# Start-up path for the first pair: transposing, rotating and multiplying the layer-0 inputs through PSUM, with a separate first gather buffer

A Trainium2 kernel in raw Bass, reviewed for correctness before it was run.

## The reference

~~~python
import numpy as np
import jax
import jax.numpy as jnp
def _softmax(x, axis=-1):
    return jax.nn.softmax(x, axis=axis)
def _gelu(x):
    return jax.nn.gelu(x, approximate=True)
def _silu(x):
    return jax.nn.silu(x)
def _sigmoid(x):
    return jax.nn.sigmoid(x)
def _layernorm(x, axis=-1, eps=1e-05):
    m = jnp.mean(x, axis=axis, keepdims=True)
    v = jnp.var(x, axis=axis, keepdims=True)
    return (x - m) / jnp.sqrt(v + eps)
def _scatter_add(tgt, idx, src, axis=0):
    return tgt.at[idx].add(src)
def _segment_sum(src, seg, n):
    return jax.ops.segment_sum(src, seg, n)
kernel_name = 'mk_dlrm_tower_d1_rec_r8_e31aaa'
def setup_inputs(seed: int=0):
    np.random.seed(seed)
    _w = jnp.asarray
    def _rec_inputs():
        import jax
        import jax.numpy as jnp
        _tk = jax.random.key(seed)
        dense_ctx = jax.random.normal(jax.random.fold_in(_tk, 190), (512, 16), jnp.float32)
        ids = jnp.stack([jax.random.randint(jax.random.fold_in(_tk, 200 + f), (512,), 0, v, jnp.int32) for f, v in enumerate([125000, 12500, 125000, 125000, 125000, 1250, 1250, 1250, 1000, 1000, 1000, 12500, 1250, 125000, 1250, 125000, 1250, 125000, 125000, 1000, 1000, 1250, 12500, 1000, 12500, 12500, 1250, 125000, 12500, 1000, 12500, 1250])], axis=1)
        tbl_0 = 0.05 * jax.random.normal(jax.random.fold_in(_tk, 500 + 0), (125000, 16), jnp.float32)
        tbl_1 = 0.05 * jax.random.normal(jax.random.fold_in(_tk, 500 + 1), (12500, 16), jnp.float32)
        tbl_2 = 0.05 * jax.random.normal(jax.random.fold_in(_tk, 500 + 2), (125000, 16), jnp.float32)
        tbl_3 = 0.05 * jax.random.normal(jax.random.fold_in(_tk, 500 + 3), (125000, 16), jnp.float32)
        tbl_4 = 0.05 * jax.random.normal(jax.random.fold_in(_tk, 500 + 4), (125000, 16), jnp.float32)
        tbl_5 = 0.05 * jax.random.normal(jax.random.fold_in(_tk, 500 + 5), (1250, 16), jnp.float32)
        tbl_6 = 0.05 * jax.random.normal(jax.random.fold_in(_tk, 500 + 6), (1250, 16), jnp.float32)
        tbl_7 = 0.05 * jax.random.normal(jax.random.fold_in(_tk, 500 + 7), (1250, 16), jnp.float32)
        tbl_8 = 0.05 * jax.random.normal(jax.random.fold_in(_tk, 500 + 8), (1000, 16), jnp.float32)
        tbl_9 = 0.05 * jax.random.normal(jax.random.fold_in(_tk, 500 + 9), (1000, 16), jnp.float32)
        tbl_10 = 0.05 * jax.random.normal(jax.random.fold_in(_tk, 500 + 10), (1000, 16), jnp.float32)
        tbl_11 = 0.05 * jax.random.normal(jax.random.fold_in(_tk, 500 + 11), (12500, 16), jnp.float32)
        tbl_12 = 0.05 * jax.random.normal(jax.random.fold_in(_tk, 500 + 12), (1250, 16), jnp.float32)
        tbl_13 = 0.05 * jax.random.normal(jax.random.fold_in(_tk, 500 + 13), (125000, 16), jnp.float32)
        tbl_14 = 0.05 * jax.random.normal(jax.random.fold_in(_tk, 500 + 14), (1250, 16), jnp.float32)
        tbl_15 = 0.05 * jax.random.normal(jax.random.fold_in(_tk, 500 + 15), (125000, 16), jnp.float32)
        tbl_16 = 0.05 * jax.random.normal(jax.random.fold_in(_tk, 500 + 16), (1250, 16), jnp.float32)
        tbl_17 = 0.05 * jax.random.normal(jax.random.fold_in(_tk, 500 + 17), (125000, 16), jnp.float32)
        tbl_18 = 0.05 * jax.random.normal(jax.random.fold_in(_tk, 500 + 18), (125000, 16), jnp.float32)
        tbl_19 = 0.05 * jax.random.normal(jax.random.fold_in(_tk, 500 + 19), (1000, 16), jnp.float32)
        tbl_20 = 0.05 * jax.random.normal(jax.random.fold_in(_tk, 500 + 20), (1000, 16), jnp.float32)
        tbl_21 = 0.05 * jax.random.normal(jax.random.fold_in(_tk, 500 + 21), (1250, 16), jnp.float32)
        tbl_22 = 0.05 * jax.random.normal(jax.random.fold_in(_tk, 500 + 22), (12500, 16), jnp.float32)
        tbl_23 = 0.05 * jax.random.normal(jax.random.fold_in(_tk, 500 + 23), (1000, 16), jnp.float32)
        tbl_24 = 0.05 * jax.random.normal(jax.random.fold_in(_tk, 500 + 24), (12500, 16), jnp.float32)
        tbl_25 = 0.05 * jax.random.normal(jax.random.fold_in(_tk, 500 + 25), (12500, 16), jnp.float32)
        tbl_26 = 0.05 * jax.random.normal(jax.random.fold_in(_tk, 500 + 26), (1250, 16), jnp.float32)
        tbl_27 = 0.05 * jax.random.normal(jax.random.fold_in(_tk, 500 + 27), (125000, 16), jnp.float32)
        tbl_28 = 0.05 * jax.random.normal(jax.random.fold_in(_tk, 500 + 28), (12500, 16), jnp.float32)
        tbl_29 = 0.05 * jax.random.normal(jax.random.fold_in(_tk, 500 + 29), (1000, 16), jnp.float32)
        tbl_30 = 0.05 * jax.random.normal(jax.random.fold_in(_tk, 500 + 30), (12500, 16), jnp.float32)
        tbl_31 = 0.05 * jax.random.normal(jax.random.fold_in(_tk, 500 + 31), (1250, 16), jnp.float32)
        _rk = jax.random.fold_in(_tk, 7)
        W_top1 = 0.0693375 * jax.random.normal(jax.random.fold_in(_tk, 801), (208, 512), jnp.float32)
        W_top2 = 0.0441942 * jax.random.normal(jax.random.fold_in(_tk, 802), (512, 256), jnp.float32)
        W_top3 = 0.0625 * jax.random.normal(jax.random.fold_in(_tk, 803), (256, 1), jnp.float32)
        b_top1 = jnp.zeros((512,), jnp.float32)
        b_top2 = jnp.zeros((256,), jnp.float32)
        return (dense_ctx, ids, tbl_0, tbl_1, tbl_2, tbl_3, tbl_4, tbl_5, tbl_6, tbl_7, tbl_8, tbl_9, tbl_10, tbl_11, tbl_12, tbl_13, tbl_14, tbl_15, tbl_16, tbl_17, tbl_18, tbl_19, tbl_20, tbl_21, tbl_22, tbl_23, tbl_24, tbl_25, tbl_26, tbl_27, tbl_28, tbl_29, tbl_30, tbl_31, W_top1, b_top1, W_top2, b_top2, W_top3)
    dense_ctx, ids, tbl_0, tbl_1, tbl_2, tbl_3, tbl_4, tbl_5, tbl_6, tbl_7, tbl_8, tbl_9, tbl_10, tbl_11, tbl_12, tbl_13, tbl_14, tbl_15, tbl_16, tbl_17, tbl_18, tbl_19, tbl_20, tbl_21, tbl_22, tbl_23, tbl_24, tbl_25, tbl_26, tbl_27, tbl_28, tbl_29, tbl_30, tbl_31, W_top1, b_top1, W_top2, b_top2, W_top3 = _rec_inputs()
    def _L0_rec_setup():
        import jax, jax.numpy as jnp
        import numpy as np
        B, M, D = (2048, 32, 16)
        LAYERS = [64, 64, 64]
        key = jax.random.key(seed)
        ks = jax.random.split(key, 4)
        inp = {'embeddings': jax.random.normal(ks[0], (B, M, D), dtype=jnp.float32)}
        hk_1 = M
        for i, hk in enumerate(LAYERS):
            scale = (2.0 / (M * hk_1 + hk)) ** 0.5
            inp[f'W{i}'] = jax.random.normal(ks[i + 1], (M, hk_1, hk), dtype=jnp.float32) * scale
            hk_1 = hk
        return inp
    _L0_rec_all = _L0_rec_setup()
    _L0_rec_in = {k: v for k, v in _L0_rec_all.items() if k in ('W0', 'W1', 'W2')}
    del _L0_rec_all
    return {'dense_ctx': dense_ctx, 'ids': ids, 'tbl_0': tbl_0, 'tbl_1': tbl_1, 'tbl_2': tbl_2, 'tbl_3': tbl_3, 'tbl_4': tbl_4, 'tbl_5': tbl_5, 'tbl_6': tbl_6, 'tbl_7': tbl_7, 'tbl_8': tbl_8, 'tbl_9': tbl_9, 'tbl_10': tbl_10, 'tbl_11': tbl_11, 'tbl_12': tbl_12, 'tbl_13': tbl_13, 'tbl_14': tbl_14, 'tbl_15': tbl_15, 'tbl_16': tbl_16, 'tbl_17': tbl_17, 'tbl_18': tbl_18, 'tbl_19': tbl_19, 'tbl_20': tbl_20, 'tbl_21': tbl_21, 'tbl_22': tbl_22, 'tbl_23': tbl_23, 'tbl_24': tbl_24, 'tbl_25': tbl_25, 'tbl_26': tbl_26, 'tbl_27': tbl_27, 'tbl_28': tbl_28, 'tbl_29': tbl_29, 'tbl_30': tbl_30, 'tbl_31': tbl_31, 'W_top1': W_top1, 'b_top1': b_top1, 'W_top2': W_top2, 'b_top2': b_top2, 'W_top3': W_top3, 'L0_rec_W0': _L0_rec_in['W0'], 'L0_rec_W1': _L0_rec_in['W1'], 'L0_rec_W2': _L0_rec_in['W2']}
def reference(dense_ctx, ids, tbl_0, tbl_1, tbl_2, tbl_3, tbl_4, tbl_5, tbl_6, tbl_7, tbl_8, tbl_9, tbl_10, tbl_11, tbl_12, tbl_13, tbl_14, tbl_15, tbl_16, tbl_17, tbl_18, tbl_19, tbl_20, tbl_21, tbl_22, tbl_23, tbl_24, tbl_25, tbl_26, tbl_27, tbl_28, tbl_29, tbl_30, tbl_31, W_top1, b_top1, W_top2, b_top2, W_top3, L0_rec_W0, L0_rec_W1, L0_rec_W2):
    import jax
    import jax.numpy as jnp
    def _L0_rec_ref(embeddings, W0, W1, W2):
        import jax, jax.numpy as jnp
        import numpy as np
        B, M, D = (2048, 32, 16)
        LAYERS = [64, 64, 64]
        x0 = embeddings
        xk = x0
        outs = []
        for W in (W0, W1, W2):
            xk = jax.nn.relu(jnp.einsum('bmd,bhd,mhk->bkd', x0, xk, W))
            outs.append(jnp.sum(xk, axis=2))
        return jnp.concatenate(outs, axis=1)
    e = jnp.stack([tbl_0[ids[:, 0]], tbl_1[ids[:, 1]], tbl_2[ids[:, 2]], tbl_3[ids[:, 3]], tbl_4[ids[:, 4]], tbl_5[ids[:, 5]], tbl_6[ids[:, 6]], tbl_7[ids[:, 7]], tbl_8[ids[:, 8]], tbl_9[ids[:, 9]], tbl_10[ids[:, 10]], tbl_11[ids[:, 11]], tbl_12[ids[:, 12]], tbl_13[ids[:, 13]], tbl_14[ids[:, 14]], tbl_15[ids[:, 15]], tbl_16[ids[:, 16]], tbl_17[ids[:, 17]], tbl_18[ids[:, 18]], tbl_19[ids[:, 19]], tbl_20[ids[:, 20]], tbl_21[ids[:, 21]], tbl_22[ids[:, 22]], tbl_23[ids[:, 23]], tbl_24[ids[:, 24]], tbl_25[ids[:, 25]], tbl_26[ids[:, 26]], tbl_27[ids[:, 27]], tbl_28[ids[:, 28]], tbl_29[ids[:, 29]], tbl_30[ids[:, 30]], tbl_31[ids[:, 31]]], axis=1)
    z = _L0_rec_ref(e, L0_rec_W0, L0_rec_W1, L0_rec_W2)
    z = z.reshape(z.shape[0], -1)
    h = jnp.concatenate([z, dense_ctx], axis=1)
    h = jnp.maximum(h @ W_top1 + b_top1, 0.0)
    h = jnp.maximum(h @ W_top2 + b_top2, 0.0)
    y = h @ W_top3
    return y
_drawn_inputs = setup_inputs
def setup_inputs(seed=0):
    import zlib
    import numpy as np
    out = dict(_drawn_inputs(seed))
    spreads = {'b_top1': (0.0, 2.0), 'b_top2': (0.0, 0.8)}
    factors = {'tbl_0': 8.0,
     'tbl_1': 8.0,
     'tbl_2': 8.0,
     'tbl_3': 8.0,
     'tbl_4': 8.0,
     'tbl_5': 8.0,
     'tbl_6': 8.0,
     'tbl_7': 8.0,
     'tbl_8': 8.0,
     'tbl_9': 8.0,
     'tbl_10': 8.0,
     'tbl_11': 8.0,
     'tbl_12': 8.0,
     'tbl_13': 8.0,
     'tbl_14': 8.0,
     'tbl_15': 8.0,
     'tbl_16': 8.0,
     'tbl_17': 8.0,
     'tbl_18': 8.0,
     'tbl_19': 8.0,
     'tbl_20': 8.0,
     'tbl_21': 8.0,
     'tbl_22': 8.0,
     'tbl_23': 8.0,
     'tbl_24': 8.0,
     'tbl_25': 8.0,
     'tbl_26': 8.0,
     'tbl_27': 8.0,
     'tbl_28': 8.0,
     'tbl_29': 8.0,
     'tbl_30': 8.0,
     'tbl_31': 8.0,
     'L0_rec_W0': 3.652,
     'L0_rec_W1': 8.0,
     'L0_rec_W2': 8.0,
     'dense_ctx': 7.636}
    for name, (base, spread) in spreads.items():
        noise = np.random.default_rng([zlib.crc32(name.encode()), seed]).standard_normal(out[name].shape)
        drawn = base * np.exp(spread * noise) if base else spread * noise
        out[name] = jnp.asarray(drawn.astype(out[name].dtype))
    for name, factor in factors.items():
        out[name] = (out[name] * factor).astype(out[name].dtype)
    return out
~~~

## The kernel before

This version passed the check below.

~~~python
from contextlib import ExitStack
import numpy as np
import concourse.bass as bass
from concourse import mybir
F32 = mybir.dt.float32
I32 = mybir.dt.int32
ALU = mybir.AluOpType
ACT = mybir.ActivationFunctionType
P = 128
M = 32
D = 16
K = 64
TILE = 512
PAIR = 2 * TILE
DP = PAIR // P
NC = M * K // P
GC = 2
NG = NC // GC
LC = 4
NL = NC // LC
RING = 4
L2_ORDER = [*range(NG - LC // GC, NG), *range(NG - LC // GC)]
N0 = M // 8
HALF = M // 2
H1 = 512
H2 = 256
def build(nc, dense_t, ids, tables, w0_fwd, w0_bwd, w1, w2, w_top1, b_top1, w_top2, b_top2, w_top3, eye, y):
    B = ids.shape[0]
    NB = B // P
    NP = 2 * NB
    ND = dense_t.shape[0]
    C1 = H1 // P
    C2 = H2 // P
    NZ = 3
    x0_dram = nc.dram_tensor("x0_scratch", (NP, M, PAIR), F32, kind="Internal").ap()
    with ExitStack() as ctx:
        def sb(name, shape, dt=F32):
            return ctx.enter_context(nc.sbuf_tensor(name, shape, dt))
        def psum(name, shape):
            return ctx.enter_context(nc.psum_tensor(name, shape, F32))
        def sem(name):
            return ctx.enter_context(nc.semaphore(name))
        ids_sb = sb("ids_sb", [P, NB, M], I32)
        gath = sb("gath", [P, M * D])
        ident = sb("ident", [P, P])
        x0rep = [sb(f"x0rep{q}", [P, PAIR]) for q in range(2)]
        rot = sb("rot", [P, N0 + 1, PAIR])
        x0bc_own = [sb(f"x0bc_own{q}", [P, NC - LC, PAIR]) for q in range(2)]
        x0bc_shared = sb("x0bc_shared", [P, LC, PAIR])
        x2_sb = sb("x2_sb", [P, PAIR])
        ring = sb("ring", [P, RING, GC, PAIR])
        w0_sb = sb("w0_sb", [P, N0 + 1, K])
        w1_sb = sb("w1_sb", [P, NC, K])
        w2_sb = sb("w2_sb", [P, NC, K])
        wt1_sb = sb("wt1_sb", [P, NZ, H1])
        wt2_sb = sb("wt2_sb", [P, C1, H2])
        wt3_sb = sb("wt3_sb", [P, C2])
        bt1_sb = sb("bt1_sb", [P, C1])
        bt2_sb = sb("bt2_sb", [P, C2])
        relu_z = [sb(f"relu_z{l}", [P, TILE]) for l in range(NZ)]
        z = [sb(f"z{l}", [P, P]) for l in range(NZ)]
        h1 = relu_z[1][:].rearrange("p (c n) -> p c n", n=P)
        h2 = relu_z[2][:, 0:C2 * P].rearrange("p (c n) -> p c n", n=P)
        y_sb = sb("y_sb", [P, NB])
        dense_sb = rot[32:32 + ND, N0, 0:P]
        wdense_sb = rot[32:32 + ND, N0, TILE:TILE + H1]
        w0_bwd_sb = ring[:, 0, 0, 0:(N0 + 1) * K].rearrange("p (c k) -> p c k", k=K)
        acc = [psum(f"acc{n}", [P, TILE]) for n in range(2)]
        x1_ps = psum("x1_ps", [P, PAIR])
        x2_ps = psum("x2_ps", [P, PAIR])
        aux = psum("aux", [P, PAIR])
        ids_in = sem("ids_in")
        ident_in = sem("ident_in")
        w0_in = sem("w0_in")
        w0b_in = sem("w0b_in")
        w1_in = sem("w1_in")
        w2_in = sem("w2_in")
        mlp_in = sem("mlp_in")
        dense_in = sem("dense_in")
        w0_sym = sem("w0_sym")
        gathered = sem("gathered")
        transposed = sem("transposed")
        x0rows_ready = sem("x0rows_ready")
        x0rep_ready = sem("x0rep_ready")
        x0_stored = [sem(f"x0_stored{q}") for q in range(2)]
        rot_in = [sem(f"rot_in{n}") for n in range(2)]
        bc_in = [[sem(f"bc_in{q}_{g}") for g in range(NL)] for q in range(2)]
        p0_dve = sem("p0_dve")
        p0_pool = sem("p0_pool")
        p1_ready = sem("p1_ready")
        p2_dve = sem("p2_dve")
        p2_pool = sem("p2_pool")
        p0_used = sem("p0_used")
        p1_used = sem("p1_used")
        p2_used = sem("p2_used")
        x1_ready = sem("x1_ready")
        x2_ready = sem("x2_ready")
        x2_sb_ready = sem("x2_sb_ready")
        acc_read = sem("acc_read")
        z_step = sem("z_step")
        z_last = sem("z_last")
        z_added = [sem(f"z_added{l}") for l in range(NZ)]
        h1_mm = sem("h1_mm")
        h1_ready = sem("h1_ready")
        h2_mm = sem("h2_mm")
        h2_ready = sem("h2_ready")
        y_mm = sem("y_mm")
        y_ready = sem("y_ready")
        y_out = sem("y_out")
        P2_POOL = (1, 4)
        T_AT = (3, 7)
        P2_DVE = NG - len(P2_POOL)
        def p0_dve_done(pair, n):
            if isinstance(pair, int) and pair < 2:
                return 3 * pair + n
            return 2 * pair + 2 + n
        def x0_chunks(q, c, n):
            if c < NC - LC:
                return x0bc_own[q][:, c:c + n, :]
            return x0bc_shared[:, c - (NC - LC):c - (NC - LC) + n, :]
        block = ctx.enter_context(nc.Block())
        @block.sync
        def _(sp):
            SLOT = M * PAIR
            def store_x0(q, base, rows_ready):
                sp.wait_ge(x0rows_ready, rows_ready)
                dst = bass.AP(x0_dram.tensor, base, [[PAIR, M], [1, PAIR]])
                sp.dma_start(dst, x0rep[q][0:M, :]).then_inc(x0_stored[q], 16)
            def load_rot(q, rows_ready, used):
                sp.wait_ge(x0rows_ready, rows_ready)
                if used is not None:
                    sp.wait_ge(p0_used, used)
                for c in range(N0):
                    for jj in range(4):
                        sp.dma_start(rot[M * jj:M * jj + M, c, :],
                                     x0rep[q][4 * c + jj:4 * c + jj + M, :]).then_inc(rot_in[c // 2], 16)
                sp.dma_start(rot[0:HALF, N0, :], x0rep[q][HALF:M, :]).then_inc(rot_in[1], 16)
            def load_bc(q, g, base):
                for half in range(2):
                    src = bass.AP(x0_dram.tensor, base + (2 * LC * g + half) * PAIR,
                                  [[0, P // 2], [2 * PAIR, LC], [1, PAIR]])
                    sp.dma_start(x0_chunks(q, LC * g, LC)[64 * half:64 * half + 64, :, :],
                                 src).then_inc(bc_in[q][g], 16)
            def load_shared(pair):
                sp.wait_ge(p2_used, NL * (pair - 1) + 1)
                load_bc(pair % 2, NL - 1, pair * SLOT)
            def load_dense(col):
                sp.dma_start(dense_sb, dense_t[:, bass.ds(col, P)]).then_inc(dense_in, 16)
            def next_block(i):
                if i >= 1:
                    sp.wait_ge(h1_mm, i)
                load_dense(i * P)
                for q in range(2):
                    pair = 2 * i + q
                    if q == 0:
                        load_shared(pair + 1)
                        store_x0(q, (pair + 2) * SLOT, pair + 3)
                    load_rot(q, pair + 3, pair + 2)
                    if q == 1:
                        load_shared(pair + 1)
                    sp.wait_ge(x0_stored[q], 16 * (i + 2))
                    for g in range(NL - 1):
                        sp.wait_ge(p2_used, NL * pair + g + 2)
                        load_bc(q, g, (pair + 2) * SLOT)
                    if q == 0:
                        store_x0(1, (pair + 3) * SLOT, pair + 4)
            sp.dma_start(ids_sb[:], ids.rearrange("(t p) f -> p t f", p=P)).then_inc(ids_in, 16)
            sp.dma_start(ident[:], eye).then_inc(ident_in, 16)
            sp.dma_start(w0_sb[:], w0_fwd).then_inc(w0_in, 16)
            sp.dma_start(w0_bwd_sb, w0_bwd).then_inc(w0b_in, 16)
            sp.dma_start(w1_sb[:], w1.rearrange("(c a) h k -> (a h) c k", a=2)).then_inc(w1_in, 16)
            sp.dma_start(w2_sb[:], w2.rearrange("(c a) h k -> (a h) c k", a=2)).then_inc(w2_in, 16)
            for half in range(2):
                sp.dma_start(wt1_sb[64 * half:64 * half + 64, :, :],
                             w_top1[0:NZ * K, :].rearrange("(l k) n -> k l n", k=K)).then_inc(mlp_in, 16)
            sp.dma_start(wdense_sb, w_top1[NZ * K:NZ * K + ND, :]).then_inc(mlp_in, 16)
            sp.dma_start(wt2_sb[:], w_top2.rearrange("(c p) n -> p c n", p=P)).then_inc(mlp_in, 16)
            sp.dma_start(wt3_sb[:], w_top3).then_inc(mlp_in, 16)
            sp.dma_start(bt1_sb[:], b_top1).then_inc(mlp_in, 16)
            sp.dma_start(bt2_sb[:], b_top2).then_inc(mlp_in, 16)
            for q in range(2):
                store_x0(q, q * SLOT, q + 1)
                load_rot(q, q + 1, q or None)
                sp.wait_ge(x0_stored[q], 16)
                for g in range(NL - q):
                    load_bc(q, g, q * SLOT)
            for i in range(NB - 1):
                next_block(i)
            sp.wait_ge(h1_mm, NB - 1)
            load_dense((NB - 1) * P)
            load_shared(NP - 1)
        @block.gpsimd
        def _(pool):
            gathers = [(t, f) for t in range(NB) for f in range(M)]
            steps = [0]
            GATHERS = (4, 10, 6, 12)
            def gather(n):
                for t, f in gathers[:n]:
                    if f == 0 and t >= 1:
                        pool.wait_ge(transposed, 2 * t)
                    pool.indirect_dma_start(
                        out=gath[:, D * f:D * f + D], out_offset=None, in_=tables[f],
                        in_offset=bass.IndirectOffsetOnAxis(ap=ids_sb[:, t, f:f + 1], axis=0),
                    ).then_inc(gathered, 16)
                del gathers[:n]
            def add(out, a, b, then):
                nc.gpsimd.tensor_tensor(out, a, b, ALU.add).then_inc(then, 1)
            def sum_z(l, q, unit):
                r = relu_z[l]
                pool.wait_ge(acc_read, unit + 1)
                add(r[:, 0:256], r[:, 0:256], r[:, 256:512], z_step)
                steps[0] += 1
                pool.wait_ge(z_step, steps[0])
                if q == 0:
                    add(z[l][:], r[:, 0:128], r[:, 128:256], z_added[l])
                else:
                    add(r[:, 0:128], r[:, 0:128], r[:, 128:256], z_step)
                    steps[0] += 1
                    pool.wait_ge(z_step, steps[0])
                    add(z[l][:], z[l][:], r[:, 0:128], z_added[l])
            def half_chunk(pair):
                pool.wait_ge(x0rep_ready, pair + 1)
                pool.wait_ge(rot_in[1], 144 * (pair + 1))
                nc.gpsimd.tensor_tensor(rot[0:HALF, N0, :], x0rep[pair % 2][0:HALF, :], rot[0:HALF, N0, :],
                                        ALU.mult).then_inc(p0_pool, 1)
            def layer2(pair, g):
                pool.wait_ge(x2_sb_ready, pair + 1)
                pool.wait_ge(bc_in[pair % 2][g * GC // LC], 32 * (pair // 2 + 1))
                for c in range(GC * g, GC * g + GC):
                    chunk = x0_chunks(pair % 2, c, 1)[:, 0, :]
                    pool.wait_ge(p1_ready, NG * pair + g + 1)
                    nc.gpsimd.tensor_tensor(chunk, chunk, x2_sb[:], ALU.mult).then_inc(p2_pool, 1)
            pool.wait_ge(ids_in, 16)
            gather(M)
            gather(M)
            for p in range(NP):
                i, q = divmod(p, 2)
                if p >= 1:
                    sum_z(2, 1 - q, 3 * p)
                if 1 <= p < NP - 1 and q == 0:
                    half_chunk(p + 1)
                if q == 1:
                    sum_z(0, q, 3 * p - 1)
                    gather(GATHERS[1])
                    if 1 <= p < NP - 1:
                        half_chunk(p + 1)
                if p >= 2 and q == 0:
                    gather(GATHERS[3])
                if q == 1:
                    sum_z(1, q, 3 * p + 1)
                layer2(p, P2_POOL[0])
                if q == 0:
                    if i >= 1:
                        pool.wait_ge(h1_mm, i)
                    sum_z(0, q, 3 * p - 1 if p else 0)
                    sum_z(1, q, 3 * p + 1)
                layer2(p, P2_POOL[1])
                gather(GATHERS[0] if q == 0 else GATHERS[2])
        @block.scalar
        def _(act):
            def spread(bank, x_ps, ready):
                for t in range(2):
                    for half in range(2):
                        last = nc.scalar.activation(x_ps[64 * half:64 * half + 64, TILE * t:TILE * t + TILE],
                                                    bank[64 * t:64 * t + 64, :], ACT.Relu)
                last.then_inc(ready, 1)
            def spread_sb(bank, n):
                if not (isinstance(n, int) and n == 0):
                    act.wait_ge(p2_pool, GC * len(P2_POOL) * n)
                for t in range(2):
                    for half in range(2):
                        last = nc.scalar.activation(x2_sb[64 * half:64 * half + 64, TILE * t:TILE * t + TILE],
                                                    bank[64 * t:64 * t + 64, :], ACT.Relu)
                last.then_inc(x2_sb_ready, 1)
            def keep_z(bank, l):
                nc.scalar.activation(relu_z[l][:], bank[:], ACT.Relu).then_inc(acc_read, 1)
            def copy_x0(pair, q):
                act.wait_ge(transposed, pair + 1)
                for r, ready in enumerate((None, x0rows_ready, None, x0rep_ready)):
                    last = nc.scalar.activation(x0rep[q][M * r:M * r + M, :], aux[0:M, :], ACT.Copy)
                    if ready is not None:
                        last.then_inc(ready, 1)
            def finish_h1(block_, z1_added):
                act.wait_ge(h1_mm, block_ + 1)
                act.wait_ge(z_added[1], z1_added)
                for c in range(C1):
                    nc.scalar.activation(h1[:, c, :], aux[:, P * c:P * c + P], ACT.Relu,
                                         bias=bt1_sb[:, c:c + 1]).then_inc(h1_ready, 1)
            def finish_h2(block_, z2_added):
                act.wait_ge(h2_mm, block_ + 1)
                act.wait_ge(z_added[2], z2_added)
                for c in range(C2):
                    last = nc.scalar.activation(h2[:, c, :], aux[:, TILE + P * c:TILE + P * c + P], ACT.Relu,
                                                bias=bt2_sb[:, c:c + 1])
                last.then_inc(h2_ready, 1)
            def finish_y(block_):
                act.wait_ge(y_mm, block_ + 1)
                nc.scalar.activation(y_sb[:, bass.ds(block_, 1)], aux[:, TILE + 256:TILE + 257], ACT.Copy).then_inc(y_ready, 1)
                act.wait_ge(y_ready, block_ + 1)
                act.dma_start(y[bass.ds(block_ * P, P), :], y_sb[:, bass.ds(block_, 1)]).then_inc(y_out, 16)
            def two_pairs(i, first, last):
                for q in range(2):
                    p = 2 * i + q
                    bank, other = acc[(3 * q + 1) % 2], acc[(3 * q + 2) % 2]
                    act.wait_ge(p1_used, NG * (p + 1))
                    if not (first and q == 0):
                        act.wait_ge(p2_dve, P2_DVE * p)
                    spread(bank, x2_ps, x2_ready)
                    if not (first and q == 0):
                        act.wait_ge(z_added[1], p)
                    spread_sb(bank, p)
                    if q == 1 and not first:
                        act.wait_ge(h2_mm, i)
                    keep_z(bank, 1)
                    if q == 0 and not first:
                        finish_h1(i - 1, p + 1)
                    if q == 1 and not first:
                        finish_h2(i - 1, p)
                    if not (last and q == 1):
                        act.wait_ge(p0_used, p + 2)
                        act.wait_ge(p1_ready, NG * (p + 1))
                        spread(other, x1_ps, x1_ready)
                        act.wait_ge(z_added[0], p + 1)
                        keep_z(other, 0)
                    if q == 0 and not last:
                        for r in range(2):
                            act.wait_ge(p0_dve, p0_dve_done(p + r, 3 if first else 2))
                            if not first:
                                act.wait_ge(p0_pool, p + r - 1)
                            act.wait_ge(x0_stored[r], 16 * (i + 1))
                            copy_x0(p + 2 + r, r)
                    if last and q == 1:
                        bank = other
                    act.wait_ge(p2_used, NL * (p + 1))
                    if not (first and q == 0):
                        act.wait_ge(z_added[2], p)
                    if q == 1 and not first:
                        act.wait_ge(y_mm, i)
                    keep_z(bank, 2)
                    if q == 1 and not first:
                        finish_y(i - 1)
            copy_x0(0, 0)
            copy_x0(1, 1)
            act.wait_ge(p0_used, 1)
            spread(acc[0], x1_ps, x1_ready)
            keep_z(acc[0], 0)
            act.wait_ge(mlp_in, 7 * 16)
            two_pairs(0, True, False)
            with act.Fori(1, NB - 1) as i:
                two_pairs(i, False, False)
            two_pairs(NB - 1, False, True)
            finish_h1(NB - 1, NP)
            finish_h2(NB - 1, NP)
            finish_y(NB - 1)
            act.wait_ge(y_out, 16 * NB)
        @block.vector
        def _(dve):
            def layer0(pair, q, every):
                dve.wait_ge(x0rep_ready, pair + 1)
                xr = x0rep[q]
                for n in range(2):
                    chunks = rot[:, 2 * n:2 * n + 2, :]
                    dve.wait_ge(rot_in[n], (128, 144)[n] * (pair + 1))
                    nc.vector.tensor_tensor(chunks, xr[:].unsqueeze(1).broadcast_to([P, 2, PAIR]),
                                            chunks, ALU.mult).then_inc(p0_dve, 1)
                if every:
                    nc.vector.tensor_tensor(rot[0:HALF, N0, :], xr[0:HALF, :], rot[0:HALF, N0, :],
                                            ALU.mult).then_inc(p0_dve, 1)
            x1_bc = x1_ps[:].unsqueeze(1).broadcast_to([P, GC, PAIR])
            x2_bc = x2_ps[:].unsqueeze(1).broadcast_to([P, GC, PAIR])
            def two_pairs(i, first, last):
                for q in range(2):
                    p = 2 * i + q
                    dve.wait_ge(x1_ready, p + 1)
                    for g in range(NG):
                        if g % 2 == 0:
                            dve.wait_ge(bc_in[q][g * GC // LC], 32 * (i + 1))
                        if not (first and q == 0 and g < RING):
                            dve.wait_ge(p1_used, NG * p + g + 1 - RING)
                        nc.vector.tensor_tensor(ring[:, g % RING, :, :], x0_chunks(q, GC * g, GC), x1_bc,
                                                ALU.mult).then_inc(p1_ready, 1)
                    if not (last and q == 1):
                        layer0(p + 1, 1 - q, first and q == 0)
                    dve.wait_ge(x2_ready, p + 1)
                    for g in L2_ORDER:
                        if g in P2_POOL:
                            continue
                        chunk = x0_chunks(q, GC * g, GC)
                        nc.vector.tensor_tensor(chunk, chunk, x2_bc, ALU.mult).then_inc(p2_dve, 1)
            dve.wait_ge(w0_in, 16)
            dve.wait_ge(w0b_in, 16)
            for rows, cs in ((slice(M, 2 * M), slice(0, 1)), (slice(2 * M, P), slice(0, 1)), (slice(0, P), slice(1, N0)), (slice(0, HALF), slice(N0, N0 + 1))):
                last = nc.vector.tensor_tensor(w0_sb[rows, cs, :], w0_sb[rows, cs, :], w0_bwd_sb[rows, cs, :], ALU.add)
            last.then_inc(w0_sym, 1)
            dve.wait_ge(w0_sym, 1)
            layer0(0, 0, True)
            two_pairs(0, True, False)
            with dve.Fori(1, NB - 1) as i:
                two_pairs(i, False, False)
            two_pairs(NB - 1, False, True)
            r = relu_z[2]
            dve.wait_ge(acc_read, 3 * NP)
            nc.vector.tensor_tensor(r[:, 0:256], r[:, 0:256], r[:, 256:512], ALU.add).then_inc(z_last, 1)
            dve.wait_ge(z_last, 1)
            nc.vector.tensor_tensor(r[:, 0:128], r[:, 0:128], r[:, 128:256], ALU.add).then_inc(z_last, 1)
            dve.wait_ge(z_last, 2)
            dve.wait_ge(z_added[2], NP - 1)
            nc.vector.tensor_tensor(z[2][:], z[2][:], r[:, 0:128], ALU.add).then_inc(z_added[2], 1)
        @block.tensor
        def _(pe):
            def both(bank, w, prod, start, stop):
                for t in range(2):
                    last = nc.tensor.matmul(bank[64 * t:64 * t + 64, :], w, prod[:, TILE * t:TILE * t + TILE],
                                            start=start, stop=stop)
                return last
            def transpose_x0(q):
                g = gath[:].rearrange("p (m d) -> p m d", d=D)
                for dd in range(DP):
                    last = nc.tensor.transpose(aux[0:M, P * dd:P * dd + P], g[:, :, DP * q + dd], ident[:])
                last.then_inc(transposed, 1)
            def layer0(pair, bank, every):
                for c in range(N0):
                    if c % 2 == 0:
                        pe.wait_ge(p0_dve, p0_dve_done(pair, c // 2 + 1))
                    both(bank, w0_sb[:, c, :], rot[:, c, :], c == 0, False)
                if every:
                    pe.wait_ge(p0_dve, p0_dve_done(pair, 3))
                else:
                    pe.wait_ge(p0_pool, pair - 1)
                both(bank, w0_sb[0:HALF, N0, :], rot[0:HALF, N0, :], False, True).then_inc(p0_used, 1)
            def mlp_h1(block_):
                for l in range(NZ):
                    if l == NZ - 1:
                        pe.wait_ge(dense_in, 16 * (block_ + 1))
                        for c in range(C1):
                            nc.tensor.matmul(aux[:, P * c:P * c + P], wdense_sb[:, P * c:P * c + P], dense_sb,
                                             start=False, stop=False, skip_group_check=True)
                    pe.wait_ge(z_added[l], 2 * (block_ + 1))
                    for c in range(C1):
                        last = nc.tensor.matmul(aux[:, P * c:P * c + P], wt1_sb[:, l, P * c:P * c + P], z[l][:],
                                                start=(l == 0 and c == 0), stop=(l == NZ - 1), skip_group_check=True)
                last.then_inc(h1_mm, 1)
            def mlp_h2(block_):
                for c in range(C1):
                    pe.wait_ge(h1_ready, C1 * block_ + c + 1)
                    for n in range(C2):
                        last = nc.tensor.matmul(aux[:, TILE + P * n:TILE + P * n + P], wt2_sb[:, c, P * n:P * n + P],
                                                h1[:, c, :], start=(c == 0 and n == 0), stop=(c == C1 - 1),
                                                skip_group_check=True)
                last.then_inc(h2_mm, 1)
            def mlp_y(block_):
                pe.wait_ge(h2_ready, block_ + 1)
                for c in range(C2):
                    last = nc.tensor.matmul(aux[:, TILE + 256:TILE + 257], h2[:, c, :], wt3_sb[:, c:c + 1],
                                            start=(c == 0), stop=(c == C2 - 1))
                last.then_inc(y_mm, 1)
            def two_pairs(i, first, last):
                for q in range(2):
                    p = 2 * i + q
                    bank, other = acc[(3 * q + 1) % 2], acc[(3 * q + 2) % 2]
                    if not (first and q == 0):
                        pe.wait_ge(acc_read, 3 * p)
                    for g in range(NG):
                        pe.wait_ge(p1_ready, NG * p + g + 1)
                        for c in range(GC):
                            done = both(bank, w1_sb[:, GC * g + c, :], ring[:, g % RING, c, :],
                                        g == 0 and c == 0, g == NG - 1 and c == GC - 1)
                        done.then_inc(p1_used, 1)
                    if q == 0 and not first:
                        pe.wait_ge(x0rep_ready, 2 * i + 2)
                        mlp_h1(i - 1)
                    if q == 1 and not first:
                        if not last:
                            pe.wait_ge(x0rep_ready, 2 * i + 4)
                        mlp_h2(i - 1)
                    if not (last and q == 1):
                        pe.wait_ge(acc_read, 3 * p + 1)
                        layer0(p + 1, other, first and q == 0)
                    if last and q == 1:
                        bank = other
                    pe.wait_ge(acc_read, 3 * p + 2 - (1 if last and q == 1 else 0))
                    for n, g in enumerate(L2_ORDER):
                        if n == T_AT[0] and q == 0 and not last:
                            pe.wait_ge(gathered, 16 * M * (i + 2))
                            if not first:
                                pe.wait_ge(h1_ready, C1 * i)
                            transpose_x0(0)
                        if n == T_AT[1] and q == 0 and not last:
                            pe.wait_ge(x0rep_ready, 2 * i + 3)
                            transpose_x0(1)
                        if g in P2_POOL:
                            pe.wait_ge(p2_pool, GC * (len(P2_POOL) * p + P2_POOL.index(g) + 1))
                        else:
                            pe.wait_ge(p2_dve, P2_DVE * p + [k for k in L2_ORDER if k not in P2_POOL].index(g) + 1)
                        for c in range(GC):
                            done = both(bank, w2_sb[:, GC * g + c, :], x0_chunks(q, GC * g + c, 1)[:, 0, :],
                                        n == 0 and c == 0, n == NG - 1 and c == GC - 1)
                        if (n + 1) * GC % LC == 0:
                            done.then_inc(p2_used, 1)
                    if q == 1 and not first:
                        mlp_y(i - 1)
            pe.wait_ge(ident_in, 16)
            pe.wait_ge(gathered, 16 * M)
            transpose_x0(0)
            pe.wait_ge(x0rep_ready, 1)
            transpose_x0(1)
            pe.wait_ge(w0_sym, 1)
            layer0(0, acc[0], True)
            pe.wait_ge(w1_in, 16)
            pe.wait_ge(w2_in, 16)
            pe.wait_ge(mlp_in, 7 * 16)
            two_pairs(0, True, False)
            with pe.Fori(1, NB - 1) as i:
                two_pairs(i, False, False)
            two_pairs(NB - 1, False, True)
            mlp_h1(NB - 1)
            mlp_h2(NB - 1)
            mlp_y(NB - 1)
def layer0_rows():
    part, chunk = np.meshgrid(np.arange(P), np.arange(N0 + 1), indexing="ij")
    m = part % M
    j = 4 * chunk + part // M
    h = (m + j) % M
    return M * m + h, M * h + m
def kernel(**inputs):
    import concourse.bacc as bacc
    from concourse.bass_utils import run_bass_kernel_spmd
    fwd, bwd = layer0_rows()
    w0 = np.asarray(inputs["L0_rec_W0"]).reshape(M * M, K)
    arrays = {
        "dense_t": np.ascontiguousarray(np.asarray(inputs["dense_ctx"]).T),
        "ids": np.ascontiguousarray(inputs["ids"]),
        "w0_fwd": np.ascontiguousarray(w0[fwd]),
        "w0_bwd": np.ascontiguousarray(w0[bwd]),
        "w1": np.ascontiguousarray(inputs["L0_rec_W1"]),
        "w2": np.ascontiguousarray(inputs["L0_rec_W2"]),
        "w_top1": np.ascontiguousarray(inputs["W_top1"]),
        "b_top1": np.ascontiguousarray(np.asarray(inputs["b_top1"]).reshape(-1, P).T),
        "w_top2": np.ascontiguousarray(inputs["W_top2"]),
        "b_top2": np.ascontiguousarray(np.asarray(inputs["b_top2"]).reshape(-1, P).T),
        "w_top3": np.ascontiguousarray(np.asarray(inputs["W_top3"]).reshape(-1, P).T),
        "eye": np.eye(P, dtype=np.float32),
    }
    for f in range(M):
        arrays[f"tbl_{f}"] = np.ascontiguousarray(inputs[f"tbl_{f}"])
    nc = bacc.Bacc("TRN2", target_bir_lowering=False, num_devices=1)
    ap = {n: nc.dram_tensor(n, a.shape, mybir.dt.from_np(a.dtype), kind="ExternalInput").ap()
          for n, a in arrays.items()}
    y = nc.dram_tensor("y", (arrays["ids"].shape[0], 1), F32, kind="ExternalOutput").ap()
    build(nc, ap["dense_t"], ap["ids"], [ap[f"tbl_{f}"] for f in range(M)], ap["w0_fwd"], ap["w0_bwd"],
          ap["w1"], ap["w2"], ap["w_top1"], ap["b_top1"], ap["w_top2"], ap["b_top2"], ap["w_top3"],
          ap["eye"], y)
    r = run_bass_kernel_spmd(nc, [arrays], core_ids=[0])
    return r.results[0]["y"]
~~~

## The change

The change shortens the prologue. The first block's embedding rows are gathered into an idle half of ring slot 0 (`gath_first`), so the second block can be gathered into `gath` straight away. TensorE places the replicated and rotated field rows of pair 0 directly into PSUM with identity matmuls, the rotated ones after VectorE has appended copies of 15 fields for the wrap-around. VectorE then multiplies from PSUM into `rot`, so pair 0 no longer waits for the 17 SBUF-to-SBUF rotation DMAs. Counters for `transposed`, `x0rows_ready`, `rot_in` and `p0_dve` are shifted to match.

~~~diff
--- before.py
+++ after.py
@@ -63,8 +63,9 @@
         h2 = relu_z[2][:, 0:C2 * P].rearrange("p (c n) -> p c n", n=P)
         y_sb = sb("y_sb", [P, NB])
         dense_sb = rot[32:32 + ND, N0, 0:P]
         wdense_sb = rot[32:32 + ND, N0, TILE:TILE + H1]
+        gath_first = ring[:, 0, 1, :].rearrange("p (m d) -> p m d", d=D)
         w0_bwd_sb = ring[:, 0, 0, 0:(N0 + 1) * K].rearrange("p (c k) -> p c k", k=K)
         acc = [psum(f"acc{n}", [P, TILE]) for n in range(2)]
         x1_ps = psum("x1_ps", [P, PAIR])
         x2_ps = psum("x2_ps", [P, PAIR])
@@ -82,8 +83,10 @@
         transposed = sem("transposed")
         x0rows_ready = sem("x0rows_ready")
         x0rep_ready = sem("x0rep_ready")
         x0_stored = [sem(f"x0_stored{q}") for q in range(2)]
+        rows_placed = sem("rows_placed")
+        fields_doubled = sem("fields_doubled")
         rot_in = [sem(f"rot_in{n}") for n in range(2)]
         bc_in = [[sem(f"bc_in{q}_{g}") for g in range(NL)] for q in range(2)]
         p0_dve = sem("p0_dve")
         p0_pool = sem("p0_pool")
@@ -111,26 +114,24 @@
         T_AT = (3, 7)
         P2_DVE = NG - len(P2_POOL)
         def p0_dve_done(pair, n):
             if isinstance(pair, int) and pair < 2:
-                return 3 * pair + n
-            return 2 * pair + 2 + n
+                return 5 * pair + n
+            return 2 * pair + 4 + n
+        FIRST_ROWS = [(P, x2_ps), (P, x1_ps), (P, aux), (P, x2_ps), (HALF, x1_ps)]
         def x0_chunks(q, c, n):
             if c < NC - LC:
                 return x0bc_own[q][:, c:c + n, :]
             return x0bc_shared[:, c - (NC - LC):c - (NC - LC) + n, :]
         block = ctx.enter_context(nc.Block())
         @block.sync
         def _(sp):
             SLOT = M * PAIR
-            def store_x0(q, base, rows_ready):
-                sp.wait_ge(x0rows_ready, rows_ready)
+            def store_x0(q, base):
                 dst = bass.AP(x0_dram.tensor, base, [[PAIR, M], [1, PAIR]])
                 sp.dma_start(dst, x0rep[q][0:M, :]).then_inc(x0_stored[q], 16)
-            def load_rot(q, rows_ready, used):
-                sp.wait_ge(x0rows_ready, rows_ready)
-                if used is not None:
-                    sp.wait_ge(p0_used, used)
+            def load_rot(q, pair):
+                sp.wait_ge(p0_used, pair)
                 for c in range(N0):
                     for jj in range(4):
                         sp.dma_start(rot[M * jj:M * jj + M, c, :],
                                      x0rep[q][4 * c + jj:4 * c + jj + M, :]).then_inc(rot_in[c // 2], 16)
@@ -153,18 +154,20 @@
                 for q in range(2):
                     pair = 2 * i + q
                     if q == 0:
                         load_shared(pair + 1)
-                        store_x0(q, (pair + 2) * SLOT, pair + 3)
-                    load_rot(q, pair + 3, pair + 2)
+                        sp.wait_ge(x0rows_ready, pair + 2)
+                        store_x0(0, (pair + 2) * SLOT)
+                    load_rot(q, pair + 2)
                     if q == 1:
                         load_shared(pair + 1)
                     sp.wait_ge(x0_stored[q], 16 * (i + 2))
                     for g in range(NL - 1):
                         sp.wait_ge(p2_used, NL * pair + g + 2)
                         load_bc(q, g, (pair + 2) * SLOT)
                     if q == 0:
-                        store_x0(1, (pair + 3) * SLOT, pair + 4)
+                        sp.wait_ge(x0rows_ready, pair + 3)
+                        store_x0(1, (pair + 3) * SLOT)
             sp.dma_start(ids_sb[:], ids.rearrange("(t p) f -> p t f", p=P)).then_inc(ids_in, 16)
             sp.dma_start(ident[:], eye).then_inc(ident_in, 16)
             sp.dma_start(w0_sb[:], w0_fwd).then_inc(w0_in, 16)
             sp.dma_start(w0_bwd_sb, w0_bwd).then_inc(w0b_in, 16)
@@ -177,14 +180,19 @@
             sp.dma_start(wt2_sb[:], w_top2.rearrange("(c p) n -> p c n", p=P)).then_inc(mlp_in, 16)
             sp.dma_start(wt3_sb[:], w_top3).then_inc(mlp_in, 16)
             sp.dma_start(bt1_sb[:], b_top1).then_inc(mlp_in, 16)
             sp.dma_start(bt2_sb[:], b_top2).then_inc(mlp_in, 16)
-            for q in range(2):
-                store_x0(q, q * SLOT, q + 1)
-                load_rot(q, q + 1, q or None)
-                sp.wait_ge(x0_stored[q], 16)
-                for g in range(NL - q):
-                    load_bc(q, g, q * SLOT)
+            sp.wait_ge(x0rep_ready, 1)
+            store_x0(0, 0)
+            sp.wait_ge(x0_stored[0], 16)
+            for g in range(NL):
+                load_bc(0, g, 0)
+            sp.wait_ge(x0rows_ready, 1)
+            store_x0(1, SLOT)
+            load_rot(1, 1)
+            sp.wait_ge(x0_stored[1], 16)
+            for g in range(NL - 1):
+                load_bc(1, g, SLOT)
             for i in range(NB - 1):
                 next_block(i)
             sp.wait_ge(h1_mm, NB - 1)
             load_dense((NB - 1) * P)
@@ -195,12 +203,12 @@
             steps = [0]
             GATHERS = (4, 10, 6, 12)
             def gather(n):
                 for t, f in gathers[:n]:
-                    if f == 0 and t >= 1:
-                        pool.wait_ge(transposed, 2 * t)
+                    if f == 0 and t >= 2:
+                        pool.wait_ge(transposed, 2 * t - 1)
                     pool.indirect_dma_start(
-                        out=gath[:, D * f:D * f + D], out_offset=None, in_=tables[f],
+                        out=gath[:, D * f:D * f + D] if t else gath_first[:, f, :], out_offset=None, in_=tables[f],
                         in_offset=bass.IndirectOffsetOnAxis(ap=ids_sb[:, t, f:f + 1], axis=0),
                     ).then_inc(gathered, 16)
                 del gathers[:n]
             def add(out, a, b, then):
@@ -219,9 +227,9 @@
                     pool.wait_ge(z_step, steps[0])
                     add(z[l][:], z[l][:], r[:, 0:128], z_added[l])
             def half_chunk(pair):
                 pool.wait_ge(x0rep_ready, pair + 1)
-                pool.wait_ge(rot_in[1], 144 * (pair + 1))
+                pool.wait_ge(rot_in[1], 144 * pair)
                 nc.gpsimd.tensor_tensor(rot[0:HALF, N0, :], x0rep[pair % 2][0:HALF, :], rot[0:HALF, N0, :],
                                         ALU.mult).then_inc(p0_pool, 1)
             def layer2(pair, g):
                 pool.wait_ge(x2_sb_ready, pair + 1)
@@ -274,9 +282,9 @@
                 last.then_inc(x2_sb_ready, 1)
             def keep_z(bank, l):
                 nc.scalar.activation(relu_z[l][:], bank[:], ACT.Relu).then_inc(acc_read, 1)
             def copy_x0(pair, q):
-                act.wait_ge(transposed, pair + 1)
+                act.wait_ge(transposed, pair)
                 for r, ready in enumerate((None, x0rows_ready, None, x0rep_ready)):
                     last = nc.scalar.activation(x0rep[q][M * r:M * r + M, :], aux[0:M, :], ACT.Copy)
                     if ready is not None:
                         last.then_inc(ready, 1)
@@ -323,9 +331,9 @@
                         act.wait_ge(z_added[0], p + 1)
                         keep_z(other, 0)
                     if q == 0 and not last:
                         for r in range(2):
-                            act.wait_ge(p0_dve, p0_dve_done(p + r, 3 if first else 2))
+                            act.wait_ge(p0_dve, p0_dve_done(p + r, (5, 3)[r] if first else 2))
                             if not first:
                                 act.wait_ge(p0_pool, p + r - 1)
                             act.wait_ge(x0_stored[r], 16 * (i + 1))
                             copy_x0(p + 2 + r, r)
@@ -338,13 +346,15 @@
                         act.wait_ge(y_mm, i)
                     keep_z(bank, 2)
                     if q == 1 and not first:
                         finish_y(i - 1)
-            copy_x0(0, 0)
-            copy_x0(1, 1)
+            act.wait_ge(rows_placed, 1)
+            nc.scalar.activation(x0rep[0][:], aux[:], ACT.Copy).then_inc(x0rep_ready, 1)
             act.wait_ge(p0_used, 1)
+            act.wait_ge(p0_dve, p0_dve_done(0, 5))
             spread(acc[0], x1_ps, x1_ready)
             keep_z(acc[0], 0)
+            copy_x0(1, 1)
             act.wait_ge(mlp_in, 7 * 16)
             two_pairs(0, True, False)
             with act.Fori(1, NB - 1) as i:
                 two_pairs(i, False, False)
@@ -359,9 +369,9 @@
                 dve.wait_ge(x0rep_ready, pair + 1)
                 xr = x0rep[q]
                 for n in range(2):
                     chunks = rot[:, 2 * n:2 * n + 2, :]
-                    dve.wait_ge(rot_in[n], (128, 144)[n] * (pair + 1))
+                    dve.wait_ge(rot_in[n], (128, 144)[n] * pair)
                     nc.vector.tensor_tensor(chunks, xr[:].unsqueeze(1).broadcast_to([P, 2, PAIR]),
                                             chunks, ALU.mult).then_inc(p0_dve, 1)
                 if every:
                     nc.vector.tensor_tensor(rot[0:HALF, N0, :], xr[0:HALF, :], rot[0:HALF, N0, :],
@@ -392,9 +402,17 @@
             for rows, cs in ((slice(M, 2 * M), slice(0, 1)), (slice(2 * M, P), slice(0, 1)), (slice(0, P), slice(1, N0)), (slice(0, HALF), slice(N0, N0 + 1))):
                 last = nc.vector.tensor_tensor(w0_sb[rows, cs, :], w0_sb[rows, cs, :], w0_bwd_sb[rows, cs, :], ALU.add)
             last.then_inc(w0_sym, 1)
             dve.wait_ge(w0_sym, 1)
-            layer0(0, 0, True)
+            dve.wait_ge(gathered, 16 * M)
+            nc.vector.tensor_copy(gath_first[:, M:M + HALF - 1, :],
+                                  gath_first[:, 0:HALF - 1, :]).then_inc(fields_doubled, 1)
+            dve.wait_ge(x0rep_ready, 1)
+            for c, (rows, ps) in enumerate(FIRST_ROWS):
+                dve.wait_ge(rows_placed, c + 2)
+                nc.vector.tensor_tensor(rot[0:rows, c, :], x0rep[0][0:rows, :], ps[0:rows, :],
+                                        ALU.mult).then_inc(p0_dve, 1)
+            dve.wait_ge(transposed, 1)
             two_pairs(0, True, False)
             with dve.Fori(1, NB - 1) as i:
                 two_pairs(i, False, False)
             two_pairs(NB - 1, False, True)
@@ -412,12 +430,11 @@
                 for t in range(2):
                     last = nc.tensor.matmul(bank[64 * t:64 * t + 64, :], w, prod[:, TILE * t:TILE * t + TILE],
                                             start=start, stop=stop)
                 return last
-            def transpose_x0(q):
-                g = gath[:].rearrange("p (m d) -> p m d", d=D)
+            def transpose_x0(q, g=gath[:].rearrange("p (m d) -> p m d", d=D)):
                 for dd in range(DP):
-                    last = nc.tensor.transpose(aux[0:M, P * dd:P * dd + P], g[:, :, DP * q + dd], ident[:])
+                    last = nc.tensor.transpose(aux[0:M, P * dd:P * dd + P], g[:, 0:M, DP * q + dd], ident[:])
                 last.then_inc(transposed, 1)
             def layer0(pair, bank, every):
                 for c in range(N0):
                     if c % 2 == 0:
@@ -498,15 +515,30 @@
                         if (n + 1) * GC % LC == 0:
                             done.then_inc(p2_used, 1)
                     if q == 1 and not first:
                         mlp_y(i - 1)
+            def place(ps, firsts, rows):
+                for dd in range(DP):
+                    for jj, f in enumerate(firsts):
+                        last = nc.tensor.matmul(ps[M * jj:M * jj + rows, P * dd:P * dd + P],
+                                                gath_first[:, f:f + rows, dd], ident[:], start=True, stop=True)
+                last.then_inc(rows_placed, 1)
             pe.wait_ge(ident_in, 16)
             pe.wait_ge(gathered, 16 * M)
-            transpose_x0(0)
-            pe.wait_ge(x0rep_ready, 1)
-            transpose_x0(1)
+            place(aux, [0, 0, 0, 0], M)
+            pe.wait_ge(fields_doubled, 1)
+            for c, (rows, ps) in enumerate(FIRST_ROWS):
+                if c == 2:
+                    pe.wait_ge(x0rep_ready, 1)
+                if c > 2:
+                    pe.wait_ge(p0_dve, c - 2)
+                place(ps, [4 * c + jj for jj in range(4 if rows == P else 1)], min(rows, M))
             pe.wait_ge(w0_sym, 1)
-            layer0(0, acc[0], True)
+            for c, (rows, _) in enumerate(FIRST_ROWS):
+                pe.wait_ge(p0_dve, p0_dve_done(0, c + 1))
+                done = both(acc[0], w0_sb[0:rows, c, :], rot[0:rows, c, :], c == 0, c == N0)
+            done.then_inc(p0_used, 1)
+            transpose_x0(1, gath_first)
             pe.wait_ge(w1_in, 16)
             pe.wait_ge(w2_in, 16)
             pe.wait_ge(mlp_in, 7 * 16)
             two_pairs(0, True, False)
~~~

## The check

The check is the build for the chip, then a run in the instruction-level simulator with its race detector on. The run must end, and the outputs must be finite and agree with the reference within bounds. The ways it can end:

A. it passes
B. a data race: two accesses to the same memory (SBUF, PSUM or DRAM) that nothing orders, a PSUM bank conflict among them
C. a semaphore race: a wait that different increments can meet, or an increment or clear that is not ordered with a wait and can change what the wait sees
D. deadlock or hang: instructions wait on each other for ever, whether the build finds the cycle, the simulator stops, or the run times out
E. NaN or inf turns up in an output or on the way
F. wrong values: finite, but they differ from the reference by more than the check allows
G. a read of memory that was never written or still holds another tile's data, or an access out of bounds
H. the build refuses the kernel: no space, an operand or instruction that the hardware rules do not allow, or a check of the builder such as low-precision accumulation
I. the chip stops the program with an error

## The review, before the run

**Gather semaphore (least trusted).** All gathers increment one semaphore, `gathered`, by 16.
- Before, block 1's first gather waited on `transposed >= 2`. That followed PE's `wait_ge(gathered, 16 * M)`, so only block 0's 32 gathers could make up the 512.
- Now the guard is `if f == 0 and t >= 2`, and the two `gather(M)` calls run back to back. Up to 64 gathers, worth 1024, can be in flight.
- PE's `pe.wait_ge(gathered, 16 * M)` and DVE's new `dve.wait_ge(gathered, 16 * M)` still ask for 512.
- Nothing orders block 1's increments after those waits. Increments from `gath` writes can stand in for a `gath_first` gather that has not landed.
- Sharing the Pool queue does not help. The Trainium skill's "DMA: Bandwidth & Descriptors" says DMAs on one queue are not ordered in completion, and that two in-flight DMAs sharing a semaphore can satisfy a wait early.
- The rest of the kernel keeps a semaphore per in-flight group (`rot_in[n]`, `bc_in[q][g]`, `x0_stored[q]`). This place does not.
- A second semaphore for block 0, or restoring an ordering before block 1's gathers, would close it.
- Later waits are sound. `16 * M * (i + 2)` is the total of everything issued, because block t waits on `transposed >= 2t - 1`.

**`gath_first` / ring slot 0.** It occupies `ring[:, 0, 1, :]`, while `w0_bwd_sb` uses 320 columns of `ring[:, 0, 0, :]`, so they are disjoint. DVE's first product write into `ring` follows `dve.wait_ge(transposed, 1)`. That increment comes after every `place` and after `transpose_x0(1, gath_first)` on PE. Safe.

**Field indices.** The largest read is f = 15 with 32 rows, fields 15 to 46. The copy fills 32 to 46 from 0 to 14. Chunk 4 reads fields 16 to 31, as the old half-chunk DMA did. No uninitialised read.

**PSUM reuse.**
- `aux`: ACT reads it after `rows_placed >= 1`. PE rewrites it for c = 2 after `x0rep_ready >= 1`. It is overwritten by the transpose only after PE has waited for `p0_dve` = 5.
- `x2_ps` is reused at c = 3 after `p0_dve >= 1`, and `x1_ps` at c = 4 after `p0_dve >= 2`.
- ACT's `spread` into `x1_ps` waits for `p0_dve` 5.
- The PSUM buffers total 8 banks. Each `place` matmul has start and stop set and accumulates nothing. Safe.

**Counters.**
- `p0_dve`: 5 for pair 0, 3 for pair 1 (total 8), then 2 each. `2 * pair + 4 + n` gives 10 after pair 2. ACT's `(5, 3)[r]` gives 5 and 8.
- `transposed`: 1 for pair 1, then 2 and 3 in block 0, so `copy_x0` waiting for `pair` is right.
- `x0rows_ready`: pair 1 gives 1, and the SP waits `pair + 2` and `pair + 3` match pairs 2 and 3.
- `rot_in`: pair 0 loads nothing, so 128 and 144 times `pair` are right.
- `x0rep_ready` still counts pair + 1.

**`rot`.** `load_rot(1, 1)` waits for `p0_used >= 1`, after PE has read pair 0. Rows 32 to 47 of chunk N0 hold the dense tiles, and the 16-row c = 4 write misses them.

**Deadlock.** In the placement loop PE waits on DVE for c >= 3, and in its product loop DVE waits only on earlier placements. SP waits on `x0rep_ready` and `x0rows_ready`, which need no later SP work. No cycle.

**Legality.** The matmul outputs start at partitions 0, 32, 64 and 96 with 32 columns, which "TensorE: Matmul & The Clock Gate" permits. DVE takes one PSUM input per instruction.

**Numerics.** Identity matmuls in fp32 are permutations; the products and weights match the old chunk layout.

A 19%, B 13%, C 55%, D 2%, E 1%, F 2%, G 2%, H 5%, I 1%
Forecast: C.

## The result

The version failed with a semaphore race.

~~~text
SemaphoreRace: DVE (I-1220) waits for semaphore $109 gathered >= 512, which can be met by Pool (I-316) (incremented it to 16), Pool (I-319) (incremented it to 32), Pool (I-322) (incremented it to 48), Pool (I-325) (incremented it to 64), Pool (I-328) (incremented it to 80), Pool (I-331) (incremented it to 96), Pool (I-334) (incremented it to 112), Pool (I-337) (incremented it to 128), Pool (I-340) (incremented it to 144), Pool (I-343) (incremented it to 160), Pool (I-346) (incremented it to 176), Pool (I-349) (incremented it to 192), Pool (I-352) (incremented it to 208), Pool (I-355) (incremented it to 224), Pool (I-358) (incremented it to 240), Pool (I-361) (incremented it to 256), Pool (I-364) (incremented it to 272), Pool (I-367) (incremented it to 288), Pool (I-370) (incremented it to 304), Pool (I-373) (incremented it to 320), Pool (I-376) (incremented it to 336), Pool (I-379) (incremented it to 352), Pool (I-382) (incremented it to 368), Pool (I-385) (incremented it to 384), Pool (I-388) (incremented it to 400), Pool (I-391) (incremented it to 416), Pool (I-394) (incremented it to 432), Pool (I-397) (incremented it to 448), Pool (I-400) (incremented it to 464), Pool (I-403) (incremented it to 480), Pool (I-406) (incremented it to 496), Pool (I-409) (incremented it to 512) a [cut]
~~~

## The repair

A later version passed the same check. Against the failing version:

~~~diff
--- before.py
+++ after.py
@@ -79,6 +79,7 @@
         mlp_in = sem("mlp_in")
         dense_in = sem("dense_in")
         w0_sym = sem("w0_sym")
+        first_gathered = sem("first_gathered")
         gathered = sem("gathered")
         transposed = sem("transposed")
         x0rows_ready = sem("x0rows_ready")
@@ -209,7 +210,7 @@
                     pool.indirect_dma_start(
                         out=gath[:, D * f:D * f + D] if t else gath_first[:, f, :], out_offset=None, in_=tables[f],
                         in_offset=bass.IndirectOffsetOnAxis(ap=ids_sb[:, t, f:f + 1], axis=0),
-                    ).then_inc(gathered, 16)
+                    ).then_inc(gathered if t else first_gathered, 16)
                 del gathers[:n]
             def add(out, a, b, then):
                 nc.gpsimd.tensor_tensor(out, a, b, ALU.add).then_inc(then, 1)
@@ -403,7 +404,7 @@
                 last = nc.vector.tensor_tensor(w0_sb[rows, cs, :], w0_sb[rows, cs, :], w0_bwd_sb[rows, cs, :], ALU.add)
             last.then_inc(w0_sym, 1)
             dve.wait_ge(w0_sym, 1)
-            dve.wait_ge(gathered, 16 * M)
+            dve.wait_ge(first_gathered, 16 * M)
             nc.vector.tensor_copy(gath_first[:, M:M + HALF - 1, :],
                                   gath_first[:, 0:HALF - 1, :]).then_inc(fields_doubled, 1)
             dve.wait_ge(x0rep_ready, 1)
@@ -498,7 +499,7 @@
                     pe.wait_ge(acc_read, 3 * p + 2 - (1 if last and q == 1 else 0))
                     for n, g in enumerate(L2_ORDER):
                         if n == T_AT[0] and q == 0 and not last:
-                            pe.wait_ge(gathered, 16 * M * (i + 2))
+                            pe.wait_ge(gathered, 16 * M * (i + 1))
                             if not first:
                                 pe.wait_ge(h1_ready, C1 * i)
                             transpose_x0(0)
@@ -523,7 +524,7 @@
                                                 gath_first[:, f:f + rows, dd], ident[:], start=True, stop=True)
                 last.then_inc(rows_placed, 1)
             pe.wait_ge(ident_in, 16)
-            pe.wait_ge(gathered, 16 * M)
+            pe.wait_ge(first_gathered, 16 * M)
             place(aux, [0, 0, 0, 0], M)
             pe.wait_ge(fields_doubled, 1)
             for c, (rows, ps) in enumerate(FIRST_ROWS):
~~~

## Which parts matter

Each of these was run through the same check:

- only the part of the repair at lines 82 to 82 (from `gathered = sem("gathered")`) of the failing version: failed with a semaphore race, as before
- only the part of the repair at lines 501 to 501 (from `pe.wait_ge(gathered, 16 * M * (i + 2))`) of the failing version: failed with a semaphore race, as before
- the repair without its part at lines 212 to 212 (from `).then_inc(gathered, 16)`) of the failing version: deadlocked ("DeadlockException: Deadlock detected! / simulate(): machine quiescent with 42 timeline(s) still parked — deadlock: /   core 0 I-1220: parked on SemWait { wait: SyncWait { sync_type: semaphore, id: 109, ant_name: Some("first_gathered"), wait_mode: sem_ge_imm, wait_value: Some(512), wait_reg: None }, receive_overhead_ns: 7 }")
- the repair without its part at lines 406 to 406 (from `dve.wait_ge(gathered, 16 * M)`) of the failing version: passed the check
- the repair without its part at lines 501 to 501 (from `pe.wait_ge(gathered, 16 * M * (i + 2))`) of the failing version: deadlocked ("DeadlockException: Deadlock detected! / simulate(): machine quiescent with 46 timeline(s) still parked — deadlock: /   core 0 I-108: parked on SemWait { wait: SyncWait { sync_type: semaphore, id: 112, ant_name: Some("x0rows_ready"), wait_mode: sem_ge_imm, wait_value: Some(2), wait_reg: None }, receive_overhead_ns: 0 }")
- the repair without its part at lines 526 to 526 (from `pe.wait_ge(gathered, 16 * M)`) of the failing version: passed the check

## Why

**The fault.** Three lines act together.

- The guard in `gather` became `if f == 0 and t >= 2:`, so block 1 no longer waits on `transposed`. Pool issues `gather(M)` twice in a row with nothing between.
- Every gather of both blocks ends in `.then_inc(gathered, 16)`.
- DVE's new `dve.wait_ge(gathered, 16 * M)` asks for 512, as does PE's prologue wait, `pe.wait_ge(gathered, 16 * M)`.

**The arithmetic.** `M` is 32, so block 0 is worth 32 × 16 = 512 and block 1 another 512. The message lists Pool I-316 to I-409 in steps of 3. That is 32 increments, counting from 16 to 512, which is the size of one block. The text is cut there. The code shows what else can count: block 1's 32 gathers carry the same increment, and no line holds them back until DVE or PE has passed its wait. A total of 512 can therefore mix both blocks, with some gather into `gath_first` still unlanded.

The version before passed because its guard made block 1 wait for `transposed >= 2`. PE raised that only after its own wait for 512, so only block 0 could meet the wait.

**The repair.** Block 0 counts on its own semaphore: `.then_inc(gathered if t else first_gathered, 16)`. Exactly 512 can ever arrive there, so `first_gathered >= 512` means every gather of block 0. `gathered` now starts with block 1.

The wait in `two_pairs` has to drop by one block, to `16 * M * (i + 1)`. That stays unambiguous. Block i + 2 waits for `transposed >= 2 * t - 1`, which is 2i + 3. That value is reached only by the second transpose of trip i, after the wait. This is a cure, not a silencing: the semaphore now separates the groups it has to tell apart.

**What the runs of parts show.**
- Declaring the semaphore alone, or lowering the `two_pairs` wait alone, left the race. Both blocks still shared `gathered`.
- Without the changed increment, nothing raises `first_gathered`, and DVE parked on it at 512.
- Without the lowered wait, the kernel deadlocked. PE, in `two_pairs` with i = 0 and q = 0, waits for `gathered >= 1024` before `transpose_x0(0)`. Only block 1's 512 are there. Pool, at the end of its p = 0 trip, reaches the first gather of block 2 and waits for `transposed >= 3`. PE would raise that only by the two transposes behind its wait. The printed park on `x0rows_ready` >= 2 follows from this: ACT's copy for pair 2 needs the first of those transposes.
- Leaving either the DVE wait or the PE wait on `gathered` passed. Each then waits for block 1's 512, which is no longer ambiguous.

**Not settled.** In those two passing variants, one reader of `gath_first` has no wait on `first_gathered` before its first read, yet the check raised nothing. Perhaps it takes DMAs of one queue as ordered; nothing shown says so. A pass there is not proof that the line is idle. Leaving both on `gathered` was not run. The cut tail of the message is not known, nor whether PE's wait would have been reported after DVE's.

## On a chip

It could do harm: a wait for 512 could pass on block 1's completions while a block-0 gather into `gath_first` has not landed, so DVE and PE could take stale fields into pair 0. This rests on the Trainium skill's "DMA: Bandwidth & Descriptors", which says that DMAs in flight on one semaphore can meet a wait early, with stale reads seen on trn2, and that sharing a queue does not order completion. No chip run of this kernel is shown.

## The review in hindsight

The review was right in letter and place. The deciding step was to ask what held block 1's increments back in the old version, to find it in the guard on `transposed`, and to see that `t >= 2` removed it: "Up to 64 gathers, worth 1024, can be in flight." It also named the DVE wait that the tool reported.

The proposed cure was incomplete. "A second semaphore for block 0, or restoring an ordering before block 1's gathers, would close it" does not mention that the first choice takes 512 off `gathered`. The review's next bullets approve `16 * M * (i + 2)` as the total of everything issued, and that total changes with the split. Left as it was, that wait deadlocks, as the run without its part shows. The alternative of restoring an ordering was not run.

## What to carry to other kernels

When a change gives one of two batches its own buffer and drops the wait that held the second back, check whether that wait also kept the second batch's increments off a shared semaphore. For each `wait_ge` on DMA completions, list every increment that can arrive before it passes, those already landed included; if they add up to more than the wait asks, the wait may not identify which transfers landed. Give each in-flight group its own semaphore, then recompute every later threshold on the old one: here the one left unlowered turned the race into a deadlock.
